# A change to a kernel

A Trainium2 kernel in raw Bass. Each change is traced through the code before it is run; then its result is given, and at the end why.

## The inputs

The reference program's inputs, by name, type and shape:

~~~text
x: float32 [64, 64, 256]
cond_1024: float32 [64, 256]
mask_Bx1x1xS_ff0: float32 [64, 1, 1, 64]
L0_cond_c_attn_w: float32 [256, 768]
L0_cond_c_attn_b: float32 [768]
L0_cond_c_proj_w: float32 [256, 256]
L0_cond_c_proj_b: float32 [256]
L0_cond_uk_w: float32 [256, 256]
L0_cond_uk_b: float32 [256]
L0_cond_uv_w: float32 [256, 256]
L0_cond_uv_b: float32 [256]
L0_attn_Wq: float32 [256, 256]
L0_attn_bq: float32 [256]
L0_attn_Wk: float32 [256, 256]
L0_attn_bk: float32 [256]
L0_attn_Wv: float32 [256, 256]
L0_attn_bv: float32 [256]
L0_attn_gamma: float32 [256]
L0_attn_beta: float32 [256]
L0_cond2_Wx: float32 [256, 1024]
L0_cond2_Wh: float32 [256, 1024]
L0_cond2_b: float32 [1024]
L0_ffn_w_gate: float32 [704, 256]
L0_ffn_w_up: float32 [704, 256]
L0_ffn_w_down: float32 [256, 704]
~~~

## The kernel

This version passes the check below. Parts that the changes do not touch are left out, as marked.

~~~python
from contextlib import ExitStack
import concourse.bass as bass
from concourse import mybir
from concourse.alu_op_type import AluOpType as ALU
F32 = mybir.dt.float32
F16 = mybir.dt.float16
BF16 = mybir.dt.bfloat16
ACT = mybir.ActivationFunctionType
AX = mybir.AxisListType
B = 64
S = 64
D = 256
# ... lines 13 to 16 left out
P = 128
C = D // P
NT = B * S // P
KEYS = S + 1
# ... lines 21 to 26 left out
BIASES = [("attn", 3 * D // P, 0), ("proj", C, 3 * D), ("bk", C, 4 * D), ("bv", C, 5 * D), ("lstm", GC, 6 * D)]
BIAS_C = sum(n for _, n, _ in BIASES)
W_A = 32.0
W_P = 32.0
W_L = 16.0
W_G = 8.0
W_D = 8.0
SCORE = W_A * W_A * HD ** 0.5
MASK_OUT = -10000.0
EPS_DENOM = 1e-6
EPS_LN = 1e-5
NUDGE = 1.0 - 2.0 ** -24
MAGIC = 2.0 ** 22
DRAM_IN = ["x", "cond_1024", "mask_Bx1x1xS_ff0", "L0_cond_c_attn_w", "L0_cond_c_attn_b",
# ... lines 41 to 47 stand in the diff
        self.loop, self.b, self.parity = loop, b, b % 2
    def number(self):
        return self.b if self.loop is None else self.loop * 2 + self.b
    def pair(self):
        return self.b // 2 if self.loop is None else self.loop + self.b // 2
    def count(self, nth=1, per=1, back=0):
        c = per * (self.b - back) + nth
        return c if self.loop is None else self.loop * (2 * per) + c
    def pair_count(self, back=0):
        c = 16 * (self.b // 2 - back + 1)
        return c if self.loop is None else self.loop * 16 + c
def after(eng, sem, value):
    if isinstance(value, int) and value <= 0:
        return
    eng.wait_ge(sem, value)
def pipeline(eng, depth, step, first=4):
    last = NT - 2
    def at(n):
        step([Tile(None, n - k) if 0 <= n - k < NT else None for k in range(depth)])
    for n in range(first):
        at(n)
    with eng.Fori(0, (last - first) // 2) as loop:
        for odd in range(2):
            step([Tile(loop, first + odd - k) for k in range(depth)])
    for n in range(last, NT + depth - 1):
# ... lines 73 to 80 left out
    def __init__(self, sb, name, n, room=None, small=None):
# ... lines 82 to 87 left out
    def round(self, dve, src, n, work, count, magnet_ready, ready_count, steps=range(1, STEPS + 1)):
# ... lines 89 to 95 left out
            4: lambda: dve.scalar_tensor_tensor(out=blocks(self.value, n), in0=src, scalar=NUDGE,
                                                in1=spread(self.inverse, n), op0=ALU.mult, op1=ALU.mult),
            5: lambda: dve.scalar_tensor_tensor(out=v, in0=mag, scalar=1.25 * MAGIC, in1=v, op0=ALU.max, op1=ALU.subtract),
            6: lambda: dve.scalar_tensor_tensor(out=v, in0=mag, scalar=1.25 * MAGIC, in1=v, op0=ALU.max, op1=ALU.subtract),
        }
        for k in steps:
            if k > 1:
                dve.wait_ge(work, count(k - 1))
            if k == self.SCALED + 1:
                dve.wait_ge(magnet_ready, ready_count)
            run[k]().then_inc(work, 1)
def build(nc, inp, out):
    with ExitStack() as ctx:
# ... lines 109 to 115 stand in the diff
        return ctx.enter_context(nc.semaphore(name))
    pair01 = ctx.enter_context(nc.psum_tensor("bank01", [P, 2 * 512], F32))
    bank2 = ctx.enter_context(nc.psum_tensor("bank2", [P, 512], F32))
    bank = [pair01[:, 0:512], pair01[:, 512:1024], bank2[:, :]]
    wide = ctx.enter_context(nc.psum_tensor("bank345", [P, 3 * 512], F32))
    bank += [wide[:, 512 * i:512 * i + 512] for i in range(3)]
    pair67 = ctx.enter_context(nc.psum_tensor("bank67", [P, 2 * 512], F32))
    bank += [pair67[:, 0:512], pair67[:, 512:1024]]
# ... lines 124 to 129 stand in the diff
    x1_steps = x1_dram.rearrange("(b s) d -> s b d", s=S)
    out_steps = out.rearrange("b s d -> s b d")
    bias_dram = nc.dram_tensor("bias_rows", (3, 3 * D + 3 * D + G4), BF16, kind="Internal").ap()
    vimg_dram = nc.dram_tensor("image_values", (B, 2 * H * SLOT), F16, kind="Internal").ap()
    ident = sb("ident", [P, P])
    ident16 = sb("ident16", [P, P], F16)
    head_mask = sb("head_mask", [P, P])
    head_col = sb("head_col", [P, P // HD])
    causal = sb("causal", [P, KEYS])
    ones_bf = sb("ones_bf", [96, P], BF16)
    neg_half = sb("neg_half", [P, 1])
    eps_ln = sb("eps_ln", [P, 1])
    x1T16 = [sb(f"x1T16_{i}", [P, C, B, S], F16) for i in range(2)]
# ... lines 143 to 150 left out
    lin16 = sb("lin16", [P, 2, C, 3 * D], F16)
    wx16 = sb("wx16", [P, 2, C, G4], F16)
    wh16 = sb("wh16", [P, 2, C, G4], F16)
    gu16 = sb("gu16", [P, 2, C, 2 * FF], F16)
    dn16 = sb("dn16", [P, 2, FFC, D], F16)
    img_wT = sb("img_wT", [P, C, 2 * D])
    img_b = sb("img_b", [B, 2 * D])
    cond_sb = sb("cond_sb", [B, D])
    condT = sb("condT", [P, C, B])
    img_rows = sb("img_rows", [B, 2 * D])
    kimg16 = sb("kimg16", [B, H, 4, HD], F16)
    vimg16 = sb("vimg16", [B, 2, H, SLOT], F16)
    kimgT = sb("kimgT", [P, H // 2, B], F16)
# ... lines 164 to 170 stand in the diff
    kT = sb("kT", [P, H // 2, 2, KEYS], F16)
    v16 = sb("v16", [KEYS, 2, 2, 2, H, SLOT], F16)
    mask_in = sb("mask_in", [P, 2, S])
    add_mask = sb("add_mask", [P, KEYS])
    prob = sb("prob", [P, H, KEYS])
    row_max = sb("row_max", [P, H])
    p16 = sb("p16", [P, 2, H, KEYS], F16)
    pT = sb("pT", [KEYS, 2, 2, 4, P], F16)
    o_rec = bank[5][:, 512 - H:512]
    o_sum = sb("o_sum", [P, H, HD])
    o_rows = sb("o_rows", [P, H, HD])
    onT16 = sb("onT16", [P, 2, D], F16)
    y_rows = sb("y_rows", [P, D])
# ... lines 184 to 201 left out
    sig = sb("sig", [P, 6 * B])
    tan_g = sb("tan_g", [P, 2 * B])
    cell = sb("cell", [P, 2 * B])
    fc = sb("fc", [P, 2 * B])
    ig = sb("ig", [P, 2 * B])
    warm = sb("warm", [P, 1])
    tan_c = [bank[e][:, 6 * B:8 * B] for e in range(2)]
    h_rows = sb("h_rows", [P, 2, 2, P])
    h16 = sb("h16", [P, 2, C, B], F16)
    fp4_x = Fp4(sb, "x", D, small=(bank[2][:, 0:D // BLK], bank[2][:, D // BLK:2 * D // BLK]))
    fp4_h = Fp4(sb, "h", FF, small=(wide[:, 2 * FF:2 * FF + FF // BLK], wide[:, 2 * FF + FF // BLK:2 * FF + 2 * FF // BLK]))
    xq = sb("xq", [P, D])
    xqT16 = sb("xqT16", [P, 2, D], F16)
    hqT16 = sb("hqT16", [P, 2, FFC, P], F16)
    ffn_room = sb("ffn_room", [P, 3 * FFC * D])
    at = 0
    ffn = []
    for n in (FF, FF, FF, FF, FFC * P, 2 * D, 2 * D):
        ffn.append(ffn_room[:, at:at + n])
        at += n
    gate_sig, silu, up_rows, hid, hq = ffn[0:5]
    x1_res, out_rows = [a.rearrange("p (q d) -> p q d", q=2) for a in ffn[5:7]]
    fp4_w = {k: Fp4(sb, f"w_{k}", FFC * D, (ffn_room[:, FFC * D * i:FFC * D * (i + 1)],
                                            hqT16[:, :, :, :].rearrange("p a k n -> p (a k n)").bitcast(BF16)))
# ... lines 226 to 232 stand in the diff
        rstd_ready z_ready zg_ready xb_ready x1_ready x1_ps x1T_hi x1T_lo x1_stored
        gates_ps sig_if sig_o tanh_g i_g cell_ready tanh_c h_ready h_hi h_lo
# ... lines 235 to 241 stand in the diff
    pT_sb = [sem(f"pT_sb{g}") for g in range(4)]
    x1_loaded = [sem(f"x1_loaded{i}") for i in range(2)]
    out_stored = [sem(f"out_stored{i}") for i in range(2)]
    w_loaded = {k: sem(f"w_loaded_{k}") for k in ("img_b",) +
                ("attn", "proj", "wx", "wh", "wq", "wk", "wv", "uk", "uv", "gate", "up", "down", "small", "cond", "bias_cols",
                 "bias")}
    block = ctx.enter_context(nc.Block())
    rows = lambda w: w.rearrange("(c p) n -> p c n", p=P)
    JOBS = ["attn", "uk", "uv", "proj", "wq", "wk", "wv"]
    prob_room = prob[:, :, :].rearrange("p h k -> p (h k)")
    raw_of = {"attn": x1T_room[0][:, 0:6 * D], "proj": x1T_room[0][:, 6 * D:8 * D],
              "wq": x1T_room[0][:, 8 * D:10 * D], "wk": x1T_room[0][:, 10 * D:12 * D],
              "wv": x1T_room[0][:, 12 * D:14 * D], "wx": x1T_room[1][:, 0:2 * G4], "wh": x1T_room[1][:, 2 * G4:4 * G4],
# ... lines 255 to 308 left out
    def unit_source(eng, k, u, i_ps):
        if i_ps is None:
# ... lines 311 to 314 left out
    def ffn_units(t4, place):
        return FFN_AT.get((t4.b, place), []) if t4 and t4.loop is None else []
    FFN_AT = {(NT - 2, "outer"): range(0, 2), (NT - 2, "heads"): range(2, 4), (NT - 1, "outer"): range(4, 6),
              (NT - 1, "ctx"): range(6, 8), (NT - 1, "mean"): range(8, 10), (NT - 1, "end"): range(10, 12)}
    SCALE_AT = {1: "down", 3: "gate", 5: "up"}
    parts3 = ((0, 0), (0, 1), (1, 0))
    def x1_part(eng, t, part):
        src = bank[2][:, D:2 * D].rearrange("p (c n) -> p c n", c=C)
        dst = [x1T16[i][:, :, bass.ds(t.number() * 2, 2), :].rearrange("p c b s -> p c (b s)") for i in range(part + 1)]
        if part == 0:
            last = eng.copy(dst[0], src)
# ... lines 326 to 328 left out
    def mask_count(t):
        c = 32 * (t.b // 2 + 1)
        return c if t.loop is None else t.loop * 32 + c
    def out_count(t):
        c = 32 * (t.b // 2)
        return c if t.loop is None else t.loop * 32 + c
    def probs_copy(eng, copy, t, g):
        eng.wait_ge(s["pT_ps"], t.count(g + 1, 4))
        after(eng, s["pv_ps"], t.count(g - 1, 4))
        copy(pT[:, g % 2, :, :, :].rearrange("k a r n -> k (a r n)"), bank[3 + g % 2].bitcast(F16)[0:KEYS, :])\
# ... lines 339 to 346 left out
    def _(sp):
# ... lines 348 to 353 left out
        sp.dma_start(cond_sb[:, :], cond).then_inc(w_loaded["cond"], 16)
        load_matrices("attn", "uk", "uv")
        at = 0
        for (name, n, _), b in zip(BIASES, (attn_b, proj_b, bk, bv, lstm_b)):
            sp.dma_start(bias_cols[:, at:at + n], b.rearrange("(p c) -> p c", c=n),
                         allow_slow_non_contiguous=True).then_inc(w_loaded["bias_cols"], 16)
            at += n
        load_matrices("proj", "wq", "wk", "wv")
        sp.dma_start(img_b[:, 0:D], uk_b.partition_broadcast(B)).then_inc(w_loaded["img_b"], 16)
        sp.dma_start(img_b[:, D:2 * D], uv_b.partition_broadcast(B)).then_inc(w_loaded["img_b"], 16)
        sp.wait_ge(s["bias_work"], 8)
        at = 0
        for name, n, row in BIASES:
# ... lines 367 to 373 stand in the diff
                     allow_slow_non_contiguous=True).then_inc(small, 16)
        sp.wait_ge(s["bias_stored"], 16 * len(BIASES))
        for i in range(3):
            sp.dma_start(bias_rows[32 * i:32 * i + 1, :], bias_dram[i:i + 1, 0:6 * D]).then_inc(w_loaded["bias"], 16)
            sp.dma_start(bias_bf["lstm"][32 * i:32 * i + 1, :, :, :],
                         bias_dram[i:i + 1, 6 * D:].rearrange("o (j h u) -> o h j u", j=4, h=2)).then_inc(w_loaded["bias"], 16)
        def late_loads():
            sp.dma_start(raw("down", C, FF), rows(w_down)).then_inc(w_loaded["down"], 16)
            sp.dma_start(raw("wx", C, G4), rows(lstm_wx)).then_inc(w_loaded["wx"], 16)
            sp.dma_start(raw("wh", C, G4), rows(lstm_wh)).then_inc(w_loaded["wh"], 16)
            sp.wait_ge(s["consts_dve"], 1)
            for k, w in (("gate", w_gate), ("up", w_up)):
                sp.dma_start(raw(k, FFC, D)[:, 0:FFC - 1, :],
                             w[0:P * (FFC - 1), :].rearrange("(c p) n -> p c n", p=P)).then_inc(w_loaded[k], 16)
                sp.dma_start(raw(k, FFC, D)[0:FFR, FFC - 1, :], w[P * (FFC - 1):FF, :]).then_inc(w_loaded[k], 16)
        def step(tiles):
# ... lines 390 to 398 stand in the diff
                    sp.dma_start(mask_in[64 * b:64 * b + 64, q, :], row.partition_broadcast(S)).then_inc(mask_loaded[q], 16)
                if t1.loop is None and t1.b == 0:
                    sp.wait_ge(s["vimg_ready"], 1)
                    sp.dma_start(vimg_dram, vimg16[:, :, :, :].rearrange("b t h c -> b (t h c)")).then_inc(s["vimg_stored"], 16)
                    sp.wait_ge(s["vimg_stored"], 16)
                after(sp, s["pv_ps"], t1.count(4, 4, back=2))
                sp.dma_start(v16[S:KEYS, q].rearrange("k b t h c -> k b (t h c)"),
                             vimg_dram[bass.ds(t1.number() * 2, 2), :].rearrange("(o b) n -> o b n", o=1))\
                    .then_inc(vimg_loaded[q], 16)
                if t1.loop is None and t1.b == 0:
                    late_loads()
            if t3:
                after(sp, s["xb_ready"], t3.count(back=1))
                sp.dma_start(x_res[:, :], x_tiles[t3.number()]).then_inc(xres_loaded, 16)
            if t5:
                sp.wait_ge(s["x1_ready"], t5.count())
                sp.dma_start(x1_tiles[t5.number()], x1_rows[:, :]).then_inc(s["x1_stored"], 16)
        pipeline(sp, 5, step, first=10)
        sp.wait_ge(s["x1_stored"], 16 * NT)
        def step(tiles):
            _, _, _, t = tiles
            if t:
                q = t.parity
                after(sp, s["out_ready"], t.count(back=2))
                if t.loop is None and t.b == 0:
                    sp.wait_ge(s["ffn_done"], len(ffn_plan))
                for e in range(2):
                    sp.dma_start(x1_res[64 * e:64 * e + 64, q, :], x1_steps[t.number() * 2 + e]).then_inc(x1_loaded[q], 16)
                after(sp, s["out_ready"], t.count())
                for e in range(2):
                    sp.dma_start(out_steps[t.number() * 2 + e], out_rows[64 * e:64 * e + 64, q, :]).then_inc(out_stored[q], 16)
        pipeline(sp, 4, step, first=6)
        for q in range(2):
            sp.wait_ge(out_stored[q], 16 * NT)
    @block.gpsimd
    def _(pool):
        pool.memset(ident[:, :], 0.0).then_inc(s["ident_zero"], 1)
        pool.wait_ge(s["ident_zero"], 1)
        pool.affine_select(out=ident[:, :], in_=ident[:, :], compare_op=ALU.not_equal, fill=1.0, base=0,
# ... lines 438 to 450 left out
        c = causal[0:S, 0:S]
        pool.affine_select(out=c, in_=c, compare_op=ALU.is_ge, fill=MASK_OUT * SCORE, base=0,
                           pattern=[[-1, S]], channel_multiplier=1).then_inc(s["ident_zero"], 1)
# ... lines 454 to 468 left out
        def step(tiles):
# ... lines 470 to 474 left out
            if t1:
                after(pool, s["scores_ps"], t1.count(2, 2, back=1))
                pool.tensor_copy(kT[:, :, :, S:KEYS].rearrange("p h b o -> p h (b o)"),
                                 kimgT[:, :, bass.ds(t1.number() * 2, 2)]).then_inc(s["kimg_in"], 1)
            if t5:
# ... lines 480 to 484 left out
                after(pool, s["x1_stored"], t5.count(per=16, nth=16, back=1))
                pool.tensor_tensor(x1_rows[:, :], zg_rows[:, :], xb_rows[:, :], ALU.add).then_inc(s["x1_ready"], 1)
            if t4:
                pool.wait_ge(xres_loaded, t4.count(per=16, nth=16))
                after(pool, s["x1_ready"], t4.count(back=1))
                pool.tensor_tensor(xb_rows[:, :], x_res[:, :], beta_sb[:, :], ALU.add).then_inc(s["xb_ready"], 1)
                if t4.loop is None and t4.b in SCALE_AT:
# ... lines 492 to 521 left out
    def _(pe):
        pe.wait_ge(s["consts_pool"], 1)
        pe.wait_ge(w_loaded["cond"], 16)
        for c in range(C):
            last = pe.transpose(bank[6][:, B * c:B * c + B], cond_sb[:, P * c:P * c + P], ident[0:B, 0:B])
        last.then_inc(s["cond_ps"], 1)
        ps_units = [p for p in plan if p[3] is not None]
        for k, u, i, i_ps in ps_units:
# ... lines 530 to 532 left out
            for dst, src in u[0](bank[SETUP_BANKS[i_ps % len(SETUP_BANKS)]]):
                p = src.shape[0]
                last = pe.transpose(dst, src, ident[0:p, 0:p])
            last.then_inc(s["w_ps"], 1)
            if k == "uv":
                pe.wait_ge(s["w_done"], i + 1)
                pe.wait_ge(s["img_work"], 1)
                for c in range(C):
                    last = pe.matmul(bank[7][0:B, :], condT[:, c, :], img_wT[:, c, :], start=c == 0, stop=c == C - 1)
                last.then_inc(s["img_ps"], 1)
            if k == "wv":
                pe.wait_ge(s["img_work"], 6)
                pe.wait_ge(s["consts_dve"], 2)
                k16 = kimg16[:, :, :, :].rearrange("b (g e) r d -> b g (e r d)", e=2)
                dst = bank[6].bitcast(F16)
                for g in range(H // 2):
                    last = pe.transpose(dst[:, B * g:B * g + B], k16[:, g, :], ident16[0:B, 0:B])
                last.then_inc(s["kimg_ps"], 1)
        def product(dst, lhs, rhs, first):
            for c in range(C):
                for a, b in parts3:
                    last = pe.matmul(dst, lhs(a, c), rhs(b, c), start=first and c == 0 and a == b,
                                     stop=c == C - 1 and (a, b) == parts3[-1], skip_group_check=True)
# ... lines 556 to 567 stand in the diff
                pe.wait_ge(s["consts_pool"], 2)
                pe.wait_ge(w_loaded["bias"], 16 * 6)
                pe.wait_ge(s["setup_done"], 1)
            after(pe, s["x1T_lo"], t.count(back=5))
            lhs = lambda a, c: xT16[:, a, P * c:P * c + P]
# ... lines 573 to 578 stand in the diff
        def qk_transpose(t):
            rows = qk16[:, :, :, :].rearrange("p (g e) r d -> p g (e r d)", e=2)
            for dst, g0, done in ((bank[0], 0, "qT_ps"), (bank[2], H // 2, "kT_ps")):
                pe.wait_ge(s["qk_split"], t.count(2 if g0 else 1, 2))
                for g in range(H // 2):
                    last = pe.transpose(dst.bitcast(F16)[:, P * g:P * g + P], rows[:, g0 + g, :], ident16[:, :])
                last.then_inc(s[done], 1)
        def scores_ready(t, e):
            if e == 0:
                pe.wait_ge(s["qT_sb"], t.count())
                pe.wait_ge(s["kT_sb"], t.count())
                pe.wait_ge(s["kimg_in"], t.count())
                pe.wait_ge(s["v_lo"], t.count())
            else:
                pe.wait_ge(s["masked"], t.count(1, 2))
        def scores(t, e):
            for g in range(4):
                for b in range(2):
# ... lines 597 to 613 left out
        def attend(t, g):
            pe.wait_ge(pT_sb[g], t.count())
            if g == 0:
                pe.wait_ge(s["v_lo"], t.count())
                pe.wait_ge(vimg_loaded[t.parity], t.pair_count())
                after(pe, s["o_norm"], t.count(back=1))
            for r in range(4):
# ... lines 621 to 623 left out
                for a, n in ((0, 2), (1, 1)):
                    for b in range(2):
                        q = slice(64 * b, 64 * b + 64)
                        out = dst[q, slot, 0:n, :]
                        last = pe.matmul(out if n == 2 else out[:, 0, :], pT[:, g % 2, a, r, q],
                                         v16[:, t.parity, b, 0:n, head, 0:HD + 1] if n == 2
                                         else v16[:, t.parity, b, 0, head, 0:HD + 1],
                                         start=a == 0, stop=True, skip_group_check=True)
            last.then_inc(s["pv_ps"], 1)
        def rows_transpose(t, dst, src, ready, done):
            pe.wait_ge(s[ready], t.count())
            for c in range(C):
                last = pe.transpose(dst[:, P * c:P * c + P], src[:, P * c:P * c + P], ident[:, :])
# ... lines 637 to 671 left out
        def ffn_transpose(t4, place):
            for i in ffn_units(t4, place):
                if i == 0:
                    pe.wait_ge(s["scaled_w"], len(FP4_JOBS))
                    pe.wait_ge(s["o_added"], NT)
                if i >= len(FFN_BANKS):
                    pe.wait_ge(s["ffn_done"], i - len(FFN_BANKS) + 1)
                for dst, src in ffn_plan[i][0](bank[FFN_BANKS[i % len(FFN_BANKS)]]):
                    p = src.shape[0]
                    last = pe.transpose(dst, src, ident[0:p, 0:p])
# ... lines 682 to 684 left out
        def lstm_bias(t, e):
            after(pe, s["h_lo"], t.count(e, 2))
            for h in range(2):
                pe.matmul(bank[e][B * h:B * h + B, :], ones_bf[:, 0:B], bias_bf["lstm"][:, h, :, :], start=True, stop=False,
                          skip_group_check=True)
        def lstm_products(t, e):
            at = t.number() * 2 + e
            for c in range(C):
                for m, a in parts3:
                    for h in range(2):
                        last = pe.matmul(bank[e][B * h:B * h + B, :], x1T16[m][:, c, :, at], half_cols(wx16, a, c, h),
                                         start=False, stop=True, skip_group_check=True)
            return last
        def lstm_state(t, e):
            for done, parts in (("h_hi", ((0, 0), (0, 1))), ("h_lo", ((1, 0),))):
                pe.wait_ge(s[done], t.count(e + 1, 2))
                for c in range(C):
                    for m, a in parts:
                        for h in range(2):
                            last = pe.matmul(bank[e][B * h:B * h + B, :], h16[:, m, c, :], half_cols(wh16, a, c, h),
                                             start=False, stop=True, skip_group_check=True)
# ... lines 706 to 713 stand in the diff
                qkv(t1)
            if t4:
                outer(t4)
                ffn_transpose(t4, "outer")
            if t2:
                probs_transpose(t2, 0)
                probs_transpose(t2, 1)
            if t1:
                qk_transpose(t1)
            if t4:
                linear_out(t4)
                for place in ("ctx", "mean"):
                    ffn_transpose(t4, place)
# ... lines 727 to 745 left out
            if t5:
                if not t4:
                    ffn_transpose(t5, "end")
                    pe.wait_ge(s["ffn_done"], max(i for i in range(len(ffn_plan)) if FFN_BANKS[i % len(FFN_BANKS)] == 0) + 1)
                    lstm_bias(Tile(None, 0), 0)
                    lstm_state(Tile(None, 0), 0)
# ... lines 752 to 779 left out
        def h_transpose(t, e):
            pe.wait_ge(s["h_ready"], t.count(e + 1, 2))
            pe.transpose(bank[e][:, 0:P], h_rows[:, t.parity, e, :], ident[:, :]).then_inc(s["hT_ps"], 1)
        def hq_transpose(t):
# ... lines 784 to 786 left out
            for k in range(FFC):
                last = pe.transpose(pair67[:, P * k:P * k + P], hq[:, P * k:P * k + P], ident[:, :])
# ... lines 789 to 797 left out
        pe.wait_ge(s["x1T_lo"], NT)
        pe.wait_ge(s["ffn_done"], len(ffn_plan))
        lstm_products(Tile(None, 0), 0).then_inc(s["gates_ps"], 1)
        def step(tiles):
            t1, t2, t3, t4 = tiles
            if t1 and not (t1.loop is None and t1.b == 0):
# ... lines 804 to 814 left out
            if t1 and t1.b < NT - 1:
                lstm_input(Tile(None, t1.b + 1), 0)
# ... lines 817 to 826 left out
        for n in range(NT + 3):
            step([Tile(None, n - k) if 0 <= n - k < NT else None for k in range(4)])
    @block.scalar
    def _(act):
        for k, u, i, i_ps in plan:
            src = unit_source(act, k, u, i_ps)
            if u[3] is None:
                continue
            act.activation(u[2], src, ACT.Copy, scale=u[4]).then_inc(s["w_hi"], 1)
        def split_hi(k, dst):
            loaded(act, k)
            act.activation(dst[:, 0], raw(k, C, G4), ACT.Copy).then_inc(s["split_hi"], 1)
        def magnet(k):
            act.wait_ge(s["quant_w"], FP4_JOBS.index(k) * Fp4.STEPS + Fp4.SCALED)
            fp4_w[k].magnitude(act, N_FP4[k]).then_inc(s["magnet_w"], 1)
        chores = {(0, 0): lambda: split_hi("wx", wx16), (1, 0): lambda: split_hi("wh", wh16), (1, 1): lambda: magnet("down"),
                  (4, 1): lambda: magnet("gate"), (7, 1): lambda: magnet("up")}
# ... lines 844 to 849 stand in the diff
                after(act, s[free], t.count(back=1))
            act.copy(dst, src).then_inc(s[done], 1)
        def exp(t, e):
            act.wait_ge(s["shifted"], t.count(e + 1, 2))
            r = slice(8 * e, 8 * e + 8)
            act.activation(prob[:, r, :], prob[:, r, :], ACT.Exp, scale=1.0 / SCORE).then_inc(s["probs"], 1)
        def probs_hi(t, e):
            r = slice(8 * e, 8 * e + 8)
            act.wait_ge(s["probs"], t.count(e + 1, 2))
            after(act, s["pT_ps"], t.count(2 * e + 2, 4, back=1))
            act.copy(p16[:, 0, r, :], prob[:, r, :]).then_inc(s["p_hi"], 1)
        def ffn_hi(t4, *places):
            for i in [i for place in places for i in ffn_units(t4, place)]:
                act.wait_ge(s["ffn_ps"], i + 1)
                _, ps, dst, _, factor = ffn_plan[i]
                act.activation(dst, ps(bank[FFN_BANKS[i % len(FFN_BANKS)]]), ACT.Copy, scale=factor).then_inc(s["ffn_hi"], 1)
        def step(tiles):
            t1, t2, t3, t4, t5 = tiles
            if t3:
                after(act, s["o_norm"], t3.count(back=1))
                act.wait_ge(s["pv_ps"], t3.count(4, 4))
                act.copy(o_sum[:, 0:O_SLOTS, :], o_ps5[:, :, 1, 0:HD])
# ... lines 872 to 879 stand in the diff
            if t4:
                act.wait_ge(s["q2_ps"], t4.count())
                after(act, s["ctx_ps"], t4.count(back=1))
                for m in range(C):
                    last = act.activation(q2T[:, m, :], bank[7][:, D + P * m:D + P * m + P], ACT.Relu,
                                          bias=bq_sb[:, m:m + 1], scale=1.0 / W_L)
                last.then_inc(s["q2_sb"], 1)
                act.wait_ge(s["kv2_ps"], t4.count())
                after(act, s["kv_ps"], t4.count(back=1))
                act.activation(k2[:, :], bank[6][:, 0:D], ACT.Relu, scale=1.0 / W_L).then_inc(s["k2_sb"], 1)
                act.activation(v2[:, :, 0:P], bank[6][:, D:2 * D].rearrange("p (c n) -> p c n", c=C), ACT.Copy,
                               scale=1.0 / W_L).then_inc(s["v2_sb"], 1)
            ffn_hi(t4, "outer")
# ... lines 893 to 895 left out
            if t1:
                hi(t1, qk16[:, :, 0, :], bank[2].rearrange("p (h d) -> p h d", d=HD), "qkv_ps", "qk_hi", "kT_ps")
            if t2:
                probs_hi(t2, 1)
            if t1:
                after(act, s["pv_ps"], t1.count(4, 4, back=2))
                for b in range(2):
                    last = act.copy(v16[0:S, t1.parity, b, 0, :, 0:HD],
                                    bank[1][64 * b:64 * b + 64, 0:D].rearrange("p (h d) -> p h d", d=HD))
                last.then_inc(s["v_hi"], 1)
            if t2:
                probs_copy(act, act.copy, t2, 0)
                probs_copy(act, act.copy, t2, 1)
            if t1:
                act.wait_ge(s["qT_ps"], t1.count())
                after(act, s["scores_ps"], t1.count(2, 2, back=1))
                act.copy(qT[:, :, :], bank[0].bitcast(F16).rearrange("p (g n) -> p g n", n=P)).then_inc(s["qT_sb"], 1)
            if t3:
# ... lines 914 to 919 stand in the diff
                after(act, s["yT_ps"], t3.count(back=1))
                act.activation(y_rows[:, :], bank[7][:, 0:D], ACT.Copy, scale=1.0 / W_P).then_inc(s["y_sb"], 1)
                hi(t3, yT16[:, 0, :], bank[6][:, D:2 * D], "yT_ps", "yT_hi", "kv2_ps")
            if t5:
                if not t4:
# ... lines 925 to 930 stand in the diff
            g = bank[e]
            act.wait_ge(s["gates_ps"], t.count(e + 1, 2))
            after(act, s["h_ready"], t.count(e, 2))
            act.activation(sig[:, 0:4 * B], g[:, 0:4 * B], ACT.Sigmoid).then_inc(s["sig_if"], 1)
            act.activation(tan_g[:, :], g[:, 6 * B:8 * B], ACT.Tanh).then_inc(s["tanh_g"], 1)
            act.activation(sig[:, 4 * B:6 * B], g[:, 4 * B:6 * B], ACT.Sigmoid).then_inc(s["sig_o"], 1)
        def lstm_tanh(t, e):
            act.wait_ge(s["cell_ready"], t.count(e + 1, 2))
            act.activation(tan_c[e], cell[:, :], ACT.Tanh).then_inc(s["tanh_c"], 1)
        def lstm_hi(t, e):
            act.wait_ge(s["hT_ps"], t.count(e + 1, 2))
            act.copy(h16[:, 0, :, :].rearrange("p c b -> p (c b)"), bank[e][:, 0:P]).then_inc(s["h_hi"], 1)
        def step(tiles):
# ... lines 944 to 962 left out
            if t4:
                act.wait_ge(s["hq_ps"], t4.count())
                after(act, s["down_ps"], t4.count(back=1))
                act.copy(hqT16[:, 0, :, :], pair67[:, 0:FFC * P].rearrange("p (k n) -> p k n", n=P))\
                    .then_inc(s["hqT_hi"], 1)
            if t2:
                act.wait_ge(s["xq_ps"], t2.count())
                after(act, s["up_ps"], t2.count(back=1))
                act.copy(by_chunk(xqT16[:, 0, :]), by_half(bank[2][:, D:2 * D])).then_inc(s["xqT_hi"], 1)
# ... lines 972 to 975 left out
    def _(dve):
# ... lines 977 to 984 left out
        dve.memset(add_mask[:, S:KEYS], 0.0)
# ... lines 986 to 990 left out
        dve.memset(v16[0:S, :, :, 0, :, HD:HD + 1], W_A)
        dve.wait_ge(s["consts_pool"], 1)
        dve.tensor_copy(ident16[:, :], ident[:, :]).then_inc(s["consts_dve"], 1)
        dve.wait_ge(s["consts_dve"], 2)
        dve.wait_ge(s["cond_ps"], 1)
        dve.tensor_copy(condT[:, :, :], bank[6][:, 0:C * B].rearrange("p (c b) -> p c b", c=C)).then_inc(s["img_work"], 1)
        dve.memset(vimg16[:, 0, :, HD:HD + 1], W_A)
        def image_rows():
# ... lines 999 to 1002 left out
            dve.tensor_tensor(img_rows[:, :], bank[7][0:B, :], img_b[:, :], ALU.add).then_inc(work, 1)
# ... lines 1004 to 1031 left out
        for k, u, i, i_ps in plan:
            src = unit_source(dve, k, u, i_ps)
            if u[3] is None:
# ... lines 1035 to 1042 left out
            if k == "wv":
                dve.wait_ge(s["kimg_ps"], 1)
                dve.tensor_copy(kimgT[:, :, :],
                                bank[6].bitcast(F16)[:, 0:H // 2 * B].rearrange("p (g b) -> p g b", b=B))
        dve.wait_ge(s["w_done"], len(plan))
        dve.wait_ge(s["consts_pool"], 2)
        dve.tensor_copy(causal[S:P, :], causal[0:S, :]).then_inc(s["v16_zero"], 1)
# ... lines 1050 to 1060 left out
        chores = {(0, 0): [lambda: weight_round("down", [1, 2, 3])],
                  (1, 0): [lambda: split_lo("wx", wx16, 1), lambda: weight_round("down", [4])],
                  (2, 0): [lambda: split_lo("wh", wh16, 2), lambda: weight_round("down", [5])],
                  (3, 0): [lambda: weight_round("down", [6]), lambda: weight_round("gate", [1])],
                  (4, 0): [lambda: weight_round("gate", [2, 3, 4])],
                  (5, 0): [lambda: weight_round("gate", [5, 6])],
                  (6, 0): [lambda: weight_round("up", [1, 2, 3])],
                  (7, 0): [lambda: weight_round("up", [4])],
                  (8, 0): [lambda: weight_round("up", [5, 6])]}
        def chore(t, half):
            if t and t.loop is None:
                for do in chores.get((t.b, half), []):
                    do()
# ... lines 1074 to 1079 stand in the diff
            dve.wait_ge(s["scores_ps"], t.count(e + 1, 2))
            after(dve, s["p_lo"], t.count(e + 1, 2, back=1))
            for side in range(2):
                at = 8 * e + 4 * side
                last = dve.tensor_tensor(prob[:, at:at + 4, :],
                                         bank[side][:, 0:4 * KEYS].rearrange("p (r k) -> p r k", k=KEYS),
                                         add_mask[:, None, :].to_broadcast([P, 4, KEYS]), ALU.add)
            last.then_inc(s["masked"], 1)
        def maxima(t, e):
            dve.wait_ge(s["masked"], t.count(e + 1, 2))
            after(dve, s["shifted"], t.count(e + 1, 2, back=1))
            dve.tensor_reduce(row_max[:, 8 * e:8 * e + 8], prob[:, 8 * e:8 * e + 8, :], AX.X, ALU.max)\
                .then_inc(s["max_ready"], 1)
        def ffn_lo(t4, place):
            for i in ffn_units(t4, place):
                dve.wait_ge(s["ffn_hi"], i + 1)
                _, ps, high, dst, factor = ffn_plan[i]
                lo_part(dve, dst, ps(bank[FFN_BANKS[i % len(FFN_BANKS)]]), factor, high).then_inc(s["ffn_done"], 1)
# ... lines 1098 to 1106 stand in the diff
                for h0, ps in ((0, o_ps5), (O_SLOTS, o_ps1)):
                    last = dve.reciprocal(o_rec[:, h0:h0 + ps.shape[1]], ps[:, :, 0, HD])
                last.then_inc(s["o_sums"], 1)
                for h0, ps in ((0, o_ps5), (O_SLOTS, o_ps1)):
                    r = slice(h0, h0 + ps.shape[1])
                    last = dve.tensor_tensor(o_sum[:, r, :], ps[:, :, 0, 0:HD], o_sum[:, r, :], ALU.add)
                last.then_inc(s["o_added"], 1)
            if t3:
                dve.wait_ge(s["o_sums"], t3.count())
                dve.wait_ge(s["o_added"], t3.count())
                after(dve, s["onT_ps"], t3.count(back=1))
                h = H // 2
                dve.tensor_tensor(o_rows[:, 0:h, :], o_sum[:, 0:h, :], o_rec[:, 0:h, None].to_broadcast([P, h, HD]), ALU.mult)
# ... lines 1120 to 1125 left out
            if t1:
                dve.wait_ge(s["qk_hi"], t1.count())
                heads = bank[2].rearrange("p (h d) -> p h d", d=HD)
                for h0, lo_at, hi_at in ((0, 2, 1), (H, 1, 2)):
                    r = slice(h0, h0 + H)
                    dve.tensor_tensor(qk16[:, r, lo_at, :], heads[:, r, :], qk16[:, r, 0, :], ALU.subtract)
                    dve.tensor_copy(qk16[:, r, hi_at, :], heads[:, r, :]).then_inc(s["qk_split"], 1)
# ... lines 1133 to 1146 left out
            if t1:
                dve.wait_ge(s["v_hi"], t1.count())
                for b in range(2):
                    last = dve.tensor_tensor(v16[0:S, t1.parity, b, 1, :, 0:HD],
                                             bank[1][64 * b:64 * b + 64, 0:D].rearrange("p (h d) -> p h d", d=HD),
                                             v16[0:S, t1.parity, b, 0, :, 0:HD], ALU.subtract)
                last.then_inc(s["v_lo"], 1)
            if t1:
                dve.wait_ge(mask_loaded[t1.parity], mask_count(t1))
                after(dve, s["masked"], t1.count(2, 2, back=1))
                dve.scalar_tensor_tensor(out=add_mask[:, 0:S], in0=mask_in[:, t1.parity, :], scalar=SCORE,
                                         in1=causal[:, 0:S], op0=ALU.mult, op1=ALU.add).then_inc(s["mask_ready"], 1)
# ... lines 1159 to 1162 left out
            if t1:
                dve.wait_ge(s["kT_ps"], t1.count())
                after(dve, s["scores_ps"], t1.count(2, 2, back=1))
                dve.tensor_copy(kT[:, :, :, 0:S], bank[2].bitcast(F16).rearrange("p (g b n) -> p g b n", b=2, n=S))\
                    .then_inc(s["kT_sb"], 1)
            if t4:
                dve.wait_ge(s["den_ready"], t4.count())
                dve.reciprocal(den_rec[:, :], den[:, :]).then_inc(s["den_inv"], 1)
                dve.wait_ge(s["den_inv"], t4.count())
                after(dve, s["resid"], t4.count(back=1))
                for m in range(C):
                    r = den_rec[:, 8 * m:8 * m + 8, None].to_broadcast([P, 8, HD])
                    last = dve.tensor_tensor(ctx_rows[:, P * m:P * m + P].rearrange("p (h d) -> p h d", d=HD),
                                             ctx_ps[:, m, 0:P].rearrange("p (h d) -> p h d", d=HD), r, ALU.mult)
                last.then_inc(s["ctx_div"], 1)
                ffn_lo(t4, "ctx")
            if t3:
                lo(t3, onT16[:, 1, :], bank[6][:, 0:D], onT16[:, 0, :], "onT_hi", "onT_lo")
            ffn_lo(t4, "heads")
            if t2:
# ... lines 1183 to 1188 stand in the diff
                dve.wait_ge(s["resid"], t4.count())
                dve.bn_stats(stats[:, :], res_rows[:, :]).then_inc(s["stats_ready"], 1)
                dve.wait_ge(s["stats_ready"], t4.count())
                after(dve, s["var_ready"], t4.count(back=1))
            if t1:
                maxima(t1, 0)
            if t4:
                dve.bn_aggr(mean_var[:, :], stats[:, :]).then_inc(s["mean_ready"], 1)
                ffn_lo(t4, "mean")
            if t3:
                lo(t3, yT16[:, 1, :], bank[6][:, D:2 * D], yT16[:, 0, :], "yT_hi", "yT_lo")
            if t1:
                masked(t1, 1)
            if t1:
                maxima(t1, 1)
            if t5:
                if not t4:
                    ffn_lo(t5, "end")
# ... lines 1207 to 1212 stand in the diff
            n = t.count(e + 1, 2)
            dve.wait_ge(s["sig_if"], n)
            dve.tensor_tensor(fc[:, :], sig[:, 2 * B:4 * B], cell[:, :], ALU.mult)
            dve.wait_ge(s["tanh_g"], n)
            dve.tensor_tensor(ig[:, :], sig[:, 0:2 * B], tan_g[:, :], ALU.mult).then_inc(s["i_g"], 1)
            dve.wait_ge(s["i_g"], n)
            dve.tensor_tensor(cell[:, :], fc[:, :], ig[:, :], ALU.add).then_inc(s["cell_ready"], 1)
        def lstm_h(t, e):
            n = t.count(e + 1, 2)
            dve.wait_ge(s["sig_o"], n)
            dve.wait_ge(s["tanh_c"], n)
            dve.tensor_tensor(h_rows[:, t.parity, e, :], sig[:, 4 * B:6 * B], tan_c[e], ALU.mult).then_inc(s["h_ready"], 1)
        def lstm_lo(t, e):
# ... lines 1226 to 1231 left out
        def quant_x(t, steps):
            fp4_x.round(dve, h_rows[:, t.parity, :, :].rearrange("p e u -> p (e u)"), D, s["quant_x"], lambda k: t.count(k, K), s["magnet_x"], t.count(), steps)
        def store_rows(t):
            q = t.parity
# ... lines 1236 to 1280 left out
                dve.wait_ge(s["hid_ready"], t3.count())
                after(dve, s["hq_ready"], t3.count(back=1))
                quant_h(t3, range(1, 4))
            if t2:
                dve.wait_ge(s["xqT_hi"], t2.count())
                dve.tensor_tensor(by_chunk(xqT16[:, 1, :]), by_half(bank[2][:, D:2 * D]), by_chunk(xqT16[:, 0, :]),
                                  ALU.subtract).then_inc(s["xqT_lo"], 1)
            if t3:
                quant_h(t3, [4])
        pipeline(dve, 5, step, first=6)
def kernel(**inputs):
    import numpy as np
    import concourse.bacc as bacc
# ... lines 1294 to 1299 stand in the diff
        args.append(nc.dram_tensor(f"in_{name}", a.shape, mybir.dt.from_np(a.dtype), kind="ExternalInput").ap())
    out = nc.dram_tensor("out", (B, S, D), F32, kind="ExternalOutput").ap()
    build(nc, args, out)
    return run_bass_kernel_spmd(nc, [arrays], core_ids=[0]).results[0]["out"]
~~~

## The check

Each version is built for the chip and then run in the instruction-level simulator with its race detector on. The run must end, and the outputs must be finite and agree with the reference within bounds. A version can fail by a data race, a semaphore race, a deadlock, NaN or inf, wrong values, a read of memory that it has not written, or a refusal by the build. The simulator fills memory that was never written with NaN and refuses most reads of bytes that still belong to an earlier tile.

## Change 1, to the kernel above

~~~diff
--- before.py
+++ after.py
@@ -41,7 +41,7 @@
            "L0_cond_c_proj_w", "L0_cond_c_proj_b", "L0_cond_uk_w", "L0_cond_uk_b", "L0_cond_uv_w",
            "L0_cond_uv_b", "L0_attn_Wq", "L0_attn_bq", "L0_attn_Wk", "L0_attn_bk", "L0_attn_Wv",
            "L0_attn_bv", "L0_attn_gamma", "L0_attn_beta", "L0_cond2_Wx", "L0_cond2_Wh",
-           "L0_cond2_b", "L0_ffn_w_gate", "L0_ffn_w_up", "L0_ffn_w_down"]
+           "L0_cond2_b", "L0_ffn_w_gate", "L0_ffn_w_up", "L0_ffn_w_down", "x_columns"]
 FP4_JOBS = ("down", "gate", "up")
 class Tile:
     def __init__(self, loop, b):
@@ -109,7 +109,7 @@
         program(nc, ctx, inp, out)
 def program(nc, ctx, inp, out):
     (x, cond, mask, attn_w, attn_b, proj_w, proj_b, uk_w, uk_b, uv_w, uv_b, wq, bq, wk, bk, wv, bv,
-     gamma, beta, lstm_wx, lstm_wh, lstm_b, w_gate, w_up, w_down) = inp
+     gamma, beta, lstm_wx, lstm_wh, lstm_b, w_gate, w_up, w_down, x_columns) = inp
     def sb(name, shape, dt=F32):
         return ctx.enter_context(nc.sbuf_tensor(name, shape, dt))
     def sem(name):
@@ -124,6 +124,7 @@
     o_ps5 = bank[5][:, 0:2 * (HD + 1) * O_SLOTS].rearrange("p (h m n) -> p h m n", m=2, n=HD + 1)
     o_ps1 = bank[1][:, 512 - 2 * (HD + 1) * (H - O_SLOTS):512].rearrange("p (h m n) -> p h m n", m=2, n=HD + 1)
     x_tiles = x.rearrange("b s d -> (b s) d").rearrange("(n p) d -> n p d", p=P)
+    x_cols_tiles = x_columns.rearrange("(c p) (n r) -> n p c r", p=P, r=P)
     mask_rows = mask.rearrange("b u v s -> b (u v s)")
     x1_dram = nc.dram_tensor("x1_rows", (B * S, D), F32, kind="Internal").ap()
     x1_tiles = x1_dram.rearrange("(n p) d -> n p d", p=P)
@@ -164,7 +165,7 @@
     gamma_sb = sb("gamma_sb", [P, D])
     beta_sb = sb("beta_sb", [P, D])
     bq_sb = sb("bq_sb", [P, C])
-    x_in = sb("x_in", [P, 2, D])
+    x_in = sb("x_in", [P, C, P])
     xT16 = sb("xT16", [P, 2, D], F16)
     qk16 = sb("qk16", [P, 2 * H, 4, HD], F16)
     qT = sb("qT", [P, H // 2, P], F16)
@@ -226,7 +227,7 @@
              for i, k in enumerate(FP4_JOBS)}
     names = """ident_zero v16_zero consts_pool consts_dve w_ps w_hi w_done bias_work bias_stored split_hi scaled_w ffn_ps ffn_hi ffn_done
         cond_ps img_ps img_work kimg_ps vimg_ready vimg_stored setup_done quant_w
-        xT_ps xT_hi xT_lo qkv_ps qk_hi qk_split v_hi v_lo qT_ps kT_ps qT_sb kT_sb kimg_in
+        xT_hi xT_lo qkv_ps qk_hi qk_split v_hi v_lo qT_ps kT_ps qT_sb kT_sb kimg_in
         mask_ready scores_ps masked max_ready shifted probs p_hi p_lo pT_ps pv_ps
         o_copied o_sums o_added o_norm onT_ps onT_hi onT_lo y_ps y_sb yT_ps yT_hi yT_lo q2_ps q2_sb kv2_ps k2_sb v2_sb
         kv_ps kv_masked ctx_ps den_ready den_inv ctx_div resid stats_ready mean_ready var_ready
@@ -235,7 +236,7 @@
         hT_ps magnet_w magnet_x magnet_h up_sb quant_x xq_ready xq_ps xqT_hi xqT_lo gate_ps up_ps gate_sig_ready gate_done hid_ready
         quant_h hq_ready hq_ps hqT_hi hqT_lo down_ps out_ready""".split()
     s = {name: sem(name) for name in names}
-    x_loaded = [sem(f"x_loaded{i}") for i in range(2)]
+    x_loaded = sem("x_loaded")
     mask_loaded = [sem(f"mask_loaded{i}") for i in range(2)]
     vimg_loaded = [sem(f"vimg_loaded{i}") for i in range(2)]
     xres_loaded = sem("xres_loaded")
@@ -367,7 +368,7 @@
             sp.dma_start(bias_dram[:, row:row + P * n].rearrange("i (p c) -> p i c", c=n),
                          bias_part[:, :, at:at + n], allow_slow_non_contiguous=True).then_inc(s["bias_stored"], 16)
             at += n
-        sp.dma_start(x_in[:, 0, :], x_tiles[0]).then_inc(x_loaded[0], 16)
+        sp.dma_start(x_in[:, :, :], x_cols_tiles[0]).then_inc(x_loaded, 16)
         sp.dma_start(gamma_sb[:, :], gamma.partition_broadcast(P)).then_inc(small, 16)
         sp.dma_start(beta_sb[:, :], beta.partition_broadcast(P)).then_inc(small, 16)
         sp.dma_start(bq_sb[:, :], bq.rearrange("(c p) -> p c", p=P),
@@ -390,9 +391,9 @@
             t1, _, t3, _, t5 = tiles
             if t1:
                 q = t1.parity
-                after(sp, s["xT_ps"], t1.count(back=2))
-                if t1.loop is not None or t1.b > 0:
-                    sp.dma_start(x_in[:, q, :], x_tiles[t1.number()]).then_inc(x_loaded[q], 16)
+                if t1.loop is not None or t1.b < NT - 1:
+                    sp.wait_ge(s["xT_lo"], t1.count())
+                    sp.dma_start(x_in[:, :, :], x_cols_tiles[t1.number() + 1]).then_inc(x_loaded, 16)
                 after(sp, s["mask_ready"], t1.count(back=2))
                 for b in range(2):
                     row = mask_rows[t1.number() * 2 + b]
@@ -556,12 +557,6 @@
             return last
         def bias(dst, name, lo, hi):
             pe.matmul(dst, ones_bf[:, :], bias_bf[name][:, lo:hi], start=True, stop=False, skip_group_check=True)
-        def x_transpose(t):
-            pe.wait_ge(x_loaded[t.parity], t.pair_count())
-            after(pe, s["masked"], t.count(2, 2, back=1))
-            for c in range(C):
-                last = pe.transpose(bank[0][:, P * c:P * c + P], x_in[:, t.parity, P * c:P * c + P], ident[:, :])
-            last.then_inc(s["xT_ps"], 1)
         def qkv(t):
             pe.wait_ge(s["xT_lo"], t.count())
             if t.loop is None and t.b == 0:
@@ -573,6 +568,7 @@
             for dst, lo, hi in ((bank[2], 0, 2 * D), (bank[1][:, 0:D], 2 * D, 3 * D)):
                 if lo:
                     after(pe, s["o_added"], t.count(back=2))
+                    after(pe, s["masked"], t.count(2, 2, back=1))
                 bias(dst, "attn", lo, hi)
                 last = product(dst, lhs, lambda b, c: attn16[:, b, c, lo:hi], False)
             last.then_inc(s["qkv_ps"], 1)
@@ -706,8 +702,6 @@
             return last
         def step(tiles):
             t1, t2, t3, t4, t5 = tiles
-            if t1:
-                x_transpose(t1)
             if t4:
                 linear_kv(t4)
             if t1:
@@ -844,6 +838,10 @@
         def chore(t, place):
             if t and t.loop is None and (t.b, place) in chores:
                 chores[t.b, place]()
+        def x_hi(t):
+            act.wait_ge(x_loaded, t.count(per=16, nth=16))
+            after(act, s["qkv_ps"], t.count(back=1))
+            act.copy(xT16[:, 0, :], x_in[:, :, :].rearrange("p c r -> p (c r)")).then_inc(s["xT_hi"], 1)
         def hi(t, dst, src, ready, done, free=None):
             act.wait_ge(s[ready], t.count())
             if free:
@@ -872,8 +870,6 @@
                 if t2:
                     act.wait_ge(s["masked"], t2.count(2, 2))
                 act.copy(o_sum[:, O_SLOTS:H, :], o_ps1[:, :, 1, 0:HD]).then_inc(s["o_copied"], 1)
-            if t1:
-                hi(t1, xT16[:, 0, :], bank[0][:, 0:D], "xT_ps", "xT_hi", "qkv_ps")
             if t2:
                 exp(t2, 0)
                 probs_hi(t2, 0)
@@ -914,6 +910,8 @@
                 hi(t3, onT16[:, 0, :], bank[6][:, 0:D], "onT_ps", "onT_hi", "y_ps")
             ffn_hi(t4, "heads", "ctx", "mean")
             chore(t1, 1)
+            if t1 and (t1.loop is not None or t1.b < NT - 1):
+                x_hi(Tile(t1.loop, t1.b + 1))
             if t3:
                 act.wait_ge(s["y_ps"], t3.count())
                 after(act, s["resid"], t3.count(back=1))
@@ -925,6 +923,7 @@
                     ffn_hi(t5, "end")
                 act.wait_ge(s["x1_ps"], t5.count())
                 x1_part(act, t5, 0)
+        x_hi(Tile(None, 0))
         pipeline(act, 5, step, first=10)
         act.activation(warm[:, :], eps_ln[:, :], ACT.Sigmoid)
         def lstm_gates(t, e):
@@ -1074,6 +1073,9 @@
         def lo(t, dst, src, high, ready, done):
             dve.wait_ge(s[ready], t.count())
             dve.tensor_tensor(dst, src, high, ALU.subtract).then_inc(s[done], 1)
+        def x_lo(t):
+            after(dve, s["qkv_ps"], t.count(back=1))
+            lo(t, xT16[:, 1, :], x_in[:, :, :].rearrange("p c r -> p (c r)"), xT16[:, 0, :], "xT_hi", "xT_lo")
         def masked(t, e):
             if e == 0:
                 dve.wait_ge(s["mask_ready"], t.count())
@@ -1098,9 +1100,6 @@
         def step(tiles):
             t1, t2, t3, t4, t5 = tiles
             ctx_ps = bank[7][:, 0:C * (P + P // HD)].rearrange("p (m n) -> p m n", m=C)
-            if t1:
-                after(dve, s["qkv_ps"], t1.count(back=1))
-                lo(t1, xT16[:, 1, :], bank[0][:, 0:D], xT16[:, 0, :], "xT_hi", "xT_lo")
             if t3:
                 dve.wait_ge(s["o_copied"], t3.count())
                 after(dve, s["o_norm"], t3.count(back=1))
@@ -1183,6 +1182,8 @@
                 probs_copy(dve, dve.tensor_copy, t2, 2)
             if t1:
                 masked(t1, 0)
+            if t1 and (t1.loop is not None or t1.b < NT - 1):
+                x_lo(Tile(t1.loop, t1.b + 1))
             if t2:
                 probs_copy(dve, dve.tensor_copy, t2, 3)
             if t4:
@@ -1207,6 +1208,7 @@
                 dve.wait_ge(s["x1T_hi"], t5.count())
                 x1_part(dve, t5, 1)
             chore(t1, 1)
+        x_lo(Tile(None, 0))
         pipeline(dve, 5, step, first=10)
         dve.memset(hq[:, FF:], 0.0)
         def lstm_cell(t, e):
@@ -1294,6 +1296,7 @@
     from concourse.bass_utils import run_bass_kernel_spmd
     nc = bacc.Bacc("TRN2", target_bir_lowering=False, num_devices=1)
     arrays, args = {}, []
+    inputs["x_columns"] = np.asarray(inputs["x"]).reshape(B * S, D).T
     for name in DRAM_IN:
         a = np.ascontiguousarray(inputs[name])
         arrays[f"in_{name}"] = a
~~~

### Trace

1. Hunks in order.
- `DRAM_IN` and the `inp` unpacking gain `x_columns`; `x_cols_tiles` views it as n p c r.
- `x_in` goes from `[P, 2, D]` to `[P, C, P]`: one slot, same 2048 bytes per partition.
- Semaphore `xT_ps` goes; `x_loaded` becomes one semaphore.
- SP: first load from the new view; in the step, a wait on `xT_lo` and a load of tile t1+1.
- PE: `x_transpose` (bank 0) and its waits on `x_loaded` and `masked` go; `qkv` gains the `masked` wait before bank 1.
- ACT: `hi` from bank 0 becomes `x_hi` from `x_in`, one tile ahead, plus one before the pipeline.
- DVE: the same with `x_lo`, after `masked(t1, 0)`.
- Host: `x_columns` is x reshaped to (B*S, D) and transposed.

2. Layout. `x_columns` is [256, 4096]. `"(c p) (n r) -> n p c r"` gives tile n, element [p, c, r] = x[128n + r, 128c + p]. The removed transpose put feature 128c + p on partition p at columns 128c + r. `xT16[:, a, P * c:P * c + P]` in `qkv` therefore sees the same matrix. Source and destination of the DMA are both [128, 2, 128], with 512-byte inner runs. The 26 names of the unpacking match the list extended at its end. Layout closes.

3. Can two loads mix on the single `x_loaded`? Load 0 gives 16. Load n+1 is issued after `sp.wait_ge(s["xT_lo"], t1.count())`, value n+1. That increment follows `xT_hi` n+1, which follows ACT's `act.wait_ge(x_loaded, ...)` at 16(n+1). So each load has fully landed before the next is issued, as the Trainium skill's DMA page asks when it warns about two DMAs in flight on one semaphore. The same chain means that ACT's and DVE's reads of `x_in` are finished before the overwrite. Closed.

4. Counts, with NT = 32.
- n = 0: before the pipeline `x_hi(Tile(None, 0))` waits 16 and skips `qkv_ps` at 0. In step 0, `Tile(None, 1)` waits 32 and `qkv_ps` 1.
- The loop starts at 10 and runs (30 - 10)/2 = 10 trips. Trip 4, odd 1: t1.b = 11, number 19; `Tile(loop, 12)` waits 32*4 + 192 + 16 = 336 = 16*21, for tile 20. `qkv_ps` waits 8 + 12 = 20.
- Trip 9, odd 1: t1 is 29, next is 30.
- n = 30 handles tile 31; n = 31 fails `t1.b < NT - 1` on all three engines. Loads, highs and lows number 32 each.

5. `xT16` reuse. ACT writes part 0 of tile n+1 after `qkv_ps` = n+1, meaning `qkv(n)` is complete. `qkv(n)` itself waited for `xT_lo`, so DVE's read of part 0 is over too. DVE writes part 1 after the same `qkv_ps` wait and `xT_hi`. PE reads after `xT_lo`. Closed for both halves.

6. Bank 0 lost its guard with `x_transpose`. Who writes it next? `qk_transpose(t1)` does, after `qk_split`. Its earlier readers are `masked(t1-1, 0/1)`. PE executes `qkv(t1)` first, with `after(pe, s["masked"], t.count(2, 2, back=1))`; for tile 5 that value is 10, both halves of tile 4. The wait sits on the same PE queue ahead of `qk_transpose`, so bank 0 is free. Scores then overwrite the f16 transposes after `qT_sb`. Closed.

7. Bank 1. `qkv` writes `bank[1][:, 0:D]`; DVE's `masked` reads columns 0 to 259. The new wait stands inside `if lo:` before `bias(dst, ...)`, so it precedes the first write to bank 1. The readers of `o_ps1` are covered by `o_added`, which DVE raises after `o_copied`. `v_hi` and `v_lo` reads of the previous tile are covered by `pe.wait_ge(s["v_lo"], ...)` in `scores_ready`.

8. Bank 2 is now written before the `masked` wait. Does a reader remain? `masked` reads `bank[side]`, sides 0 and 1 only. The kT copy of tile t1-1 is covered by the `kT_sb` wait in `scores_ready`. `x1_part` of tile t1-5 is covered by `after(pe, s["x1T_lo"], t.count(back=5))`, and DVE's part waits for ACT's. No bank 2 reader is left open, so the PSUM page's bank-and-quadrant collision does not arise.

9. `linear_kv(t4)` formerly came after the `masked` wait in PE order. Its body is left out. Its results are read from bank 6. The last readers there, `yT_hi` and `yT_lo`, produce the `yT16` it multiplies. The y copy precedes the yT transposes through `y_sb`. The printed data dependence covers these; the exact waits are not visible. When t1 is None, the old code had no `masked` wait either.

10. Cycle between ACT and DVE? In step n, DVE's `x_lo(n+1)` stands between `masked(t1, 0)` and `probs_copy(t2, 3)`. It needs `x_hi(n+1)`, which stands on ACT after the onT high part, `ffn_hi` and `chore(t1, 1)`. DVE's own `lo(t3, onT16...)` already waited for `onT_hi` before that point, so everything ACT does up to there cannot need the later `probs_copy(t2, 3)`. `ffn_hi` has units only at t4 = 30 or 31, when t1 is absent.

11. Does the chore on ACT block? `magnet("down")` at (1, 1) waits for quantisation up to `SCALED`, fed by DVE's `chores[(1, 0)]`. The call of `chore(t1, 0)` is in a left-out DVE gap, but all gaps inside the step lie before `masked(t1, 0)`; the text after it is printed and holds only `chore(t1, 1)`. So the DVE side runs before `x_lo(2)`. The pairs at tiles 4 and 7 go the same way.

12. Cycle through SP? In step n it waits `xT_lo` n+1, produced in DVE step n-1, then loads x, masks and image values. DVE step n-1 needs masks of tile n-1 and x of tile n, both issued in SP step n-1. That needs SP step n-2 finished, whose last wait is `x1_ready` of tile n-6; its input statistics come from `bn_aggr` in DVE step n-3. The chain always goes to earlier steps. In step 0, `xT_lo` = 1 comes before the pipeline, from the load issued before `pipeline(sp, ...)`. The weights in `JOBS` are loaded earlier, and `late_loads` feeds only step chores in the printed code.

13. Legality. ACT's copy and DVE's subtract now take SBUF f32 inputs; `x_in` and `xT16` both start at partition 0, so the two-input quadrant warning of the Vector page does not apply. Neither the DMA nor the operands reach PSUM. `x_tiles` remains for `x_res`. No printed line still names `xT_ps` or `x_loaded[...]`.

14. Weighing. No fault follows from the printed lines. The riskiest new access is the overwrite of the single `x_in` slot while ACT or DVE may read it; `sp.wait_ge(s["xT_lo"], t1.count())` closes it. Second is bank 1 or 0 being rewritten before the masking reads, closed by the moved `masked` wait. What remains is hidden ordering once carried by the old early wait on PE. The forecast is a pass.

Verdict before the run: it passes the check (chance of passing: 87 in 100).

### Result

The version passed the check. It also gave the right result on a Trainium2 chip.

## Why change 1 passed

A near version failed with a data race:

~~~text
PsumBankConflict: PSUM bank conflict (core 0): DVE READ(bank01) and the earlier PE WRITE(bank01) both use PSUM bank 1, partitions 0-31, and nothing orders them: the earlier instruction is PE instruction #108 and engine DVE is only synchronized with PE instructions through #94.
Prior Instruction I-1108 :  PE Matmult out=[dt.float32@bank01_set+512:[[1024, 128], [1, 256]]] in=[dt.float16@attn16_set+1280:[[3072, 128], [1, 256]], dt.float16@xT16_set+384:[[512, 128], [1, 128]]] start_tensor_calc=False stop_tensor_calc=True tile_size=(128, 128) tile_position=(0, 0)  update:S[qkv_ps]++1
[cut]
~~~

From that version to this one:

~~~diff
--- before.py
+++ after.py
@@ -569,4 +569,5 @@
                 if lo:
                     after(pe, s["o_added"], t.count(back=2))
+                    after(pe, s["masked"], t.count(2, 2, back=1))
                 bias(dst, "attn", lo, hi)
                 last = product(dst, lhs, lambda b, c: attn16[:, b, c, lo:hi], False)
@@ -574,5 +575,4 @@
         def qk_transpose(t):
             rows = qk16[:, :, :, :].rearrange("p (g e) r d -> p g (e r d)", e=2)
-            after(pe, s["masked"], t.count(2, 2, back=1))
             for dst, g0, done in ((bank[0], 0, "qT_ps"), (bank[2], H // 2, "kT_ps")):
                 pe.wait_ge(s["qk_split"], t.count(2 if g0 else 1, 2))
~~~

The weakest point is bank 1. `x_transpose`, the first call of each PE step with a t1, held `after(pe, s["masked"], t.count(2, 2, back=1))`. Standing ahead of `qkv` on the PE queue, that wait guarded bank 0 and also `qkv`, which writes `bank[1][:, 0:D]`. DVE's `masked` reads `bank[side][:, 0:4 * KEYS]` of the previous tile, 260 columns against the 256 that `qkv` writes. `scores_ready` waits only for the first half of that tile, `t.count(1, 2)`, so at tile 1, where the count for `o_added` is 0 and that wait is skipped, the second half of tile 0 can still be unread when `qkv` comes. The change moves the wait inside `if lo:`, before `bias` first writes bank 1. It also precedes `qk_transpose` on PE, so it covers bank 0.

The near version had the wait in `qk_transpose`, behind `qkv`. Its message names the write as I-1108 to `bank01_set+512`, reading `attn16` and `xT16` and raising `qkv_ps`: the last bank 1 product. The DVE read is not named in the visible part, but the only line that moved is the wait on `masked`, and the move removed the fault; this points to `masked(t, 1)` of the previous tile, side 1. DVE was synchronised with PE only through #94, the write being #108.

The rule is in the code's shared bank and in the message. The PSUM page of the Trainium skill adds that two engines in one bank and quadrant at the same time collide on the chip.

The single `x_in` slot is safe through `sp.wait_ge(s["xT_lo"], t1.count())`.

The trace in hindsight. The forecast was right. Step 7 decided it: the `masked` wait precedes `bias` on bank 1, and the near run shows the conflict without it. Step 6 closes bank 0 by PE queue order, and step 3 closes the single load slot. Step 1 has a false figure: `x_in` does not keep "the same 2048 bytes per partition", since `[P, 2, D]` in F32 is 2048 bytes and `[P, C, P]` is 2 * 128 * 4 = 1024. Nothing later in the trace rests on it. The counts of steps 4 and 6 hold on recount: 336 = 16*21 with `qkv_ps` 20 for tile 20, 10 for tile 5, ten loop trips. Step 10's argument through `onT_hi` needs a t3, so it does not cover the first two steps. Step 9 rested on the left-out body of `linear_kv`; step 11 on the left-out value of `SCALED` and the unseen call of `chore(t1, 0)`. The pass settles these doubts for this version: no race and no deadlock arose.

To carry over. When a block at the head of an engine's step is removed, list every later write on that queue that its waits also protected, and check that each moved wait still precedes the first of those writes to each shared PSUM bank.
